# A change to a kernel

A Trainium2 kernel in raw Bass. Each change is traced through the code before it is run; then its result is given, and at the end why.

## The inputs

From the reference program:

~~~python
kernel_name = 'mk_flamingo_gated_d1_seqx_r8_9073a9'
~~~

The reference program's inputs, by name, type and shape:

~~~text
x: float32 [32, 64, 512]
ctx_4096: float32 [32, 64, 512]
g_xattn: float32 [1]
g_ffn: float32 [1]
L0_xattn_Wq: float32 [4096, 512]
L0_xattn_Wk: float32 [1024, 512]
L0_xattn_Wv: float32 [1024, 512]
L0_xattn_Wd: float32 [512, 4096]
L0_ffn_gate_w: float32 [1792, 512]
L0_ffn_gate_su: float32 [1792, 4]
L0_ffn_gate_sv: float32 [4, 512]
L0_ffn_up_w: float32 [1792, 512]
L0_ffn_up_su: float32 [1792, 4]
L0_ffn_up_sv: float32 [4, 512]
L0_ffn_down_w: float32 [512, 1792]
L0_ffn_down_su: float32 [512, 4]
L0_ffn_down_sv: float32 [4, 1792]
~~~

## The kernel

This version passes the check below. Parts that the changes do not touch are left out, as marked.

~~~python
from contextlib import ExitStack
import concourse.bass as bass
from concourse import mybir
F32 = mybir.dt.float32
F32R = mybir.dt.float32r
ALU = mybir.AluOpType
ACT = mybir.ActivationFunctionType
AX = mybir.AxisListType
ds = bass.ds
P = 128
B, S, D = 32, 64, 512
T = B * S
TT = T // P
KC = D // P
HKV, G, DK = 8, 4, 128
C = 256
NCH = T // C
CB = C // S
CT = C // P
NU = HKV * NCH
NORM = NU - NCH + 3
I = 1792
NJ = I // P
NP = 3 * NJ
FC = 512
NFC = T // FC
FT = FC // P
NIG = NJ // 2
R = 4
SCALE = float(DK) ** -0.5
MASKED = -3.0e38
EPS = 1e-5
def bass_flamingo_gated_block(nc, x, ctx_t, g_xattn, g_ffn, w1, wq, wd, wf, sf_l, sf_r, out):
    with ExitStack() as es:
        def sb(name, shape, dt=F32, stack=es):
            return stack.enter_context(nc.sbuf_tensor(name, shape, dt))
        def sem(name):
            return es.enter_context(nc.semaphore(name))
        kd = nc.dram_tensor("k_scratch", [HKV, NCH, P, C], F32).ap()
        vd = nc.dram_tensor("v_scratch", [HKV, NCH, P, CT, DK], F32).ap()
        ed = nc.dram_tensor("ffn_eff_scratch", [NP, P, D], F32).ap()
# ... lines 42 to 44 left out
        tg = sb("tg", [P, 2])
# ... lines 46 to 56 left out
        X = sb("X", [P, TT, D])
# ... lines 58 to 71 left out
        with ExitStack() as two:
            wq_hi = sb("wq_hi", [P, G, KC, DK], F32R, two)
            wq_lo = sb("wq_lo", [P, G, KC, DK], F32R, two)
            wq_raw = sb("wq_raw", [P, G, KC, DK], F32, two)
            k_sb = sb("k_sb", [P, C], F32, two)
            v_sb = sb("v_sb", [P, CT, DK], F32, two)
            q_sb = sb("q_sb", [P, CB, G, S], F32, two)
            prob = sb("prob", [P, CB * G // 2, S], F32, two)
            wd_hi = sb("wd_hi", [P, 2, G, D], F32R, two)
            wd_lo = sb("wd_lo", [P, 2, G, D], F32R, two)
            wd_raw = sb("wd_raw", [P, G, D], F32, two)
            e_raw = sb("e_raw", [P, D], F32, two)
            e_eff = sb("e_eff", [P, D], F32, two)
            e_l = sb("e_l", [R, 4, P], F32, two)
            e_r = sb("e_r", [R, 4, P], F32, two)
            pt_sb = sb("pt_sb", [P, CT, G * S], F32, two)
            o_hi = sb("o_hi", [P, G, C], F32R, two)
            o_lo = sb("o_lo", [P, G, C], F32R, two)
        with ExitStack() as three:
# ... lines 91 to 99 left out
            sb("over_wd_lo1", [P, G, D], F32, three)
            dn_hi = [sb(f"dn_hi{t}", [P, D], F32R, three) for t in range(2)]
            dn_lo = [sb(f"dn_lo{t}", [P, D], F32R, three) for t in range(2)]
            sb("over_ffn_pieces", [P, 9, D], F32, three)
            f_raw = [sb(f"f_raw{t}", [P, 3, D], F32, three) for t in range(2)]
        bank = [es.enter_context(nc.psum_tensor(f"bank{i}", [P, 512], F32)) for i in range(8)]
        d_x = sem("d_x")
        d_g = sem("d_g")
        d_w1 = [sem(f"d_w1_{n}") for n in range(8)]
        d_c = sem("d_c")
        d_ko = [sem(f"d_ko{n}") for n in range(4)]
        d_vo = [sem(f"d_vo{n}") for n in range(2)]
        d_k, d_v, d_wq, d_wd = sem("d_k"), sem("d_v"), sem("d_wq"), sem("d_wd")
        d_e, d_eo = sem("d_e"), sem("d_eo")
        d_f = [sem(f"d_f{t}") for t in range(2)]
        d_out = sem("d_out")
        g_const, g_pow, g_clo = sem("g_const"), sem("g_pow"), sem("g_clo")
# ... lines 117 to 123 left out
        p_q, p_s, p_pt, p_o, p_y, p_e = sem("p_q"), sem("p_s"), sem("p_pt"), sem("p_o"), sem("p_y"), sem("p_e")
        a_q, a_exp, a_pt, a_o, a_wq, a_wd = (sem("a_q"), sem("a_exp"), sem("a_pt"), sem("a_o"), sem("a_wq"),
                                             sem("a_wd"))
        v_add, v_max, v_sub, v_sum, v_inv, v_p = (sem("v_add"), sem("v_max"), sem("v_sub"), sem("v_sum"),
                                                  sem("v_inv"), sem("v_p"))
        v_o, v_y, v_e = sem("v_o"), sem("v_y"), sem("v_e")
        p_g, p_d = sem("p_g"), sem("p_d")
        a_s, a_d = sem("a_s"), sem("a_d")
        a_f = [sem(f"a_f{t}") for t in range(2)]
        v_m, v_d, v_yf = sem("v_m"), sem("v_d"), sem("v_yf")
        def f32(ap):
            return ap.bitcast(F32)
        def three_pass(eng, to, pairs):
            terms = [t for (ah, al), (bh, bl) in pairs for t in ((ah, bh), (ah, bl), (al, bh))]
            for n, (a, b) in enumerate(terms):
                last = eng.matmul(to, a, b, start=(n == 0), stop=(n == len(terms) - 1))
            return last
# ... lines 141 to 156 left out
        def ln_pow(g, m):
            g.wait_ge(v_eps, m + 1)
            g.tensor_tensor(rstd[:, :], veps[:, :], neg_half[:, :], ALU.pow).then_inc(g_pow, 1)
# ... lines 160 to 173 left out
        def ln_hi(a, tile, n, bk):
            a.wait_ge(p_xt, n + 1)
            a.activation(xt_hi[:, :, ds(tile * P, P)], bk[:, :].rearrange("p (k t) -> p k t", k=KC),
                         ACT.Copy).then_inc(a_xt, 1)
        def ln_lo(v, tile, n, bk):
            v.wait_ge(a_xt, n + 1)
            v.tensor_tensor(xt_lo[:, :, ds(tile * P, P)], bk[:, :].rearrange("p (k t) -> p k t", k=KC),
                            f32(xt_hi[:, :, ds(tile * P, P)]), ALU.subtract).then_inc(v_xt, 1)
        block = es.enter_context(nc.Block())
        @block.sync
        def _(sp):
            def load_c(c):
                sp.wait_ge(a_chi, c)
                sp.wait_ge(g_clo, c)
                sp.dma_start(c_raw[:, :, :], ctx_t[ds(c, 1)].rearrange("a p k t -> (a p) k t")).then_inc(d_c, 16)
            def store_kv(c):
                for n in range(4):
                    sp.wait_ge(a_k, 4 * c + n + 1)
                    sp.dma_start(kd.rearrange("h c p t -> c p h t")[ds(c, 1)].rearrange("a p h t -> (a p) h t")
                                 [:, 2 * n:2 * n + 2, :],
                                 k_st[:, 2 * n:2 * n + 2, :]).then_inc(d_ko[n], 16)
                for n in range(2):
                    sp.wait_ge(v_v, 4 * c + 2 * n + 2)
                    sp.dma_start(vd.rearrange("h c p t d -> c p h (t d)")[ds(c, 1)]
                                 .rearrange("a p h n -> (a p) h n")[:, 4 * n:4 * n + 4, :],
                                 v_st[:, n, :, :, :].rearrange("p h t d -> p h (t d)")).then_inc(d_vo[n], 16)
            def load_w1(n):
                sp.dma_start(w1_raw[:, 2 * n:2 * n + 2, :],
                             w1[2 * n:2 * n + 2].rearrange("n p d -> p n d")).then_inc(d_w1[n], 16)
# ... lines 203 to 205 left out
            load_c(1)
            for n in range(4, 8):
                load_w1(n)
            for n in range(4):
                sp.dma_start(X[:, 4 * n:4 * n + 4, :], x[4 * n:4 * n + 4].rearrange("n p d -> p n d")).then_inc(d_x, 16)
            sp.dma_start(graw[:, 0:1], g_xattn[None, :].to_broadcast([P, 1])).then_inc(d_g, 16)
            sp.dma_start(graw[:, 1:2], g_ffn[None, :].to_broadcast([P, 1])).then_inc(d_g, 16)
            with sp.Fori(0, NCH - 2) as c:
                load_c(c + 2)
                store_kv(c)
            store_kv(NCH - 2)
            def load_k(u):
                sp.dma_start(k_sb[:, :], kd.rearrange("h c p t -> (h c) p t")[ds(u, 1)]
                             .rearrange("a p t -> (a p) t")).then_inc(d_k, 16)
            def load_v(u):
                sp.dma_start(v_sb[:, :, :], vd.rearrange("h c p t d -> (h c) p t d")[ds(u, 1)]
                             .rearrange("a p t d -> (a p) t d")).then_inc(d_v, 16)
            def load_e(m):
                sp.dma_start(e_raw[:, :], wf[ds(m, 1)].rearrange("a p d -> (a p) d")).then_inc(d_e, 16)
                sp.dma_start(e_l[:, :, :], sf_l[ds(m, 1)].rearrange("a r s d -> (a r) s d")).then_inc(d_e, 16)
                sp.dma_start(e_r[:, :, :], sf_r[ds(m, 1)].rearrange("a r s d -> (a r) s d")).then_inc(d_e, 16)
            for n in range(4):
                sp.wait_ge(d_ko[n], 16 * (NCH - 1))
            for n in range(2):
                sp.wait_ge(d_vo[n], 16 * (NCH - 1))
            sp.wait_ge(p_k, 4 * NCH)
            load_k(0)
            load_v(0)
            store_kv(NCH - 1)
            sp.wait_ge(p_v, 4 * NCH)
            load_e(0)
            def unit_dmas(i, with_e, more_e):
                if with_e:
                    sp.wait_ge(v_e, i + 1)
                    sp.dma_start(ed[ds(i, 1)].rearrange("a p d -> (a p) d"), e_eff[:, :]).then_inc(d_eo, 16)
                    if more_e:
                        load_e(i + 1)
                sp.wait_ge(p_o, 2 * i)
                sp.dma_start(v_sb[:, :, :], vd.rearrange("h c p t d -> (h c) p t d")[ds(i, 1)]
                             .rearrange("a p t d -> (a p) t d")).then_inc(d_v, 16)
                sp.wait_ge(p_s, i + 1)
                load_k(i + 1)
            sp.wait_ge(v_e, 1)
            sp.dma_start(ed[0], e_eff[:, :]).then_inc(d_eo, 16)
            load_e(1)
            for n in range(4):
                sp.wait_ge(d_ko[n], 16 * NCH)
            for n in range(2):
                sp.wait_ge(d_vo[n], 16 * NCH)
            sp.wait_ge(p_s, 1)
            load_k(1)
            with sp.Fori(1, NP - 1) as i:
                unit_dmas(i, True, True)
            unit_dmas(NP - 1, True, False)
            def load_f(ig, t):
                sp.dma_start(f_raw[t][:, :, :], ed.rearrange("(j n) p d -> j p n d", n=3)[ds(2 * ig + t, 1)]
                             .rearrange("a p n d -> (a p) n d")).then_inc(d_f[t], 16)
            sp.wait_ge(d_eo, 16 * NP)
            for t in range(2):
                load_f(0, t)
            with sp.Fori(NP, NU - 1) as i:
                unit_dmas(i, False, False)
            sp.wait_ge(p_o, 2 * (NU - 1))
            load_v(NU - 1)
            with sp.Fori(1, NIG) as ig:
                for t in range(2):
                    sp.wait_ge(g_f[t], 3 * ig)
                    load_f(ig, t)
            with sp.Fori(0, NFC) as c:
                sp.wait_ge(v_yf, FT * ((NIG - 1) * NFC + c + 1))
                sp.dma_start(out[ds(FT * c, FT)].rearrange("n p d -> p n d"),
                             X[:, ds(FT * c, FT), :]).then_inc(d_out, 16)
            sp.wait_ge(d_out, 16 * NFC)
        @block.tensor
        def _(pe):
            pe.wait_ge(g_const, 6)
# ... lines 282 to 305 left out
            def transposes(m):
                for p in range(2):
                    ln_transpose(pe, 2 * m + p, p, bank[4 + p], 2)
# ... lines 309 to 321 left out
            def queries(u):
# ... lines 323 to 326 left out
                for e in range(G):
# ... lines 328 to 333 left out
                    if e % 2:
                        last.then_inc(p_q, 1)
            def effective(m):
                pe.wait_ge(d_e, 48 * (m + 1))
                if not (isinstance(m, int) and m == 0):
                    pe.wait_ge(v_e, m)
                for s in range(4):
                    last = pe.matmul(bank[3][:, s * P:(s + 1) * P], e_l[:, s, :], e_r[:, s, :], start=True, stop=True)
                last.then_inc(p_e, 1)
            def prob_transposes(u):
                pe.wait_ge(v_p, u + 1)
                for s in range(4):
                    last = pe.transpose(bank[2][:, s * P:(s + 1) * P],
                                        prob[:, 2 * s:2 * s + 2, :].rearrange("p b k -> p (b k)"), ident[:, :])
                last.then_inc(p_pt, 1)
            def output(u, t):
                if t == 0:
# ... lines 351 to 354 left out
                if not (isinstance(u, int) and u == 0):
                    pe.wait_ge(v_y, 2 * u + t - 1)
                three_pass(pe, bank[6 + t][:, :],
                           [((o_hi[:, e, t * P:(t + 1) * P], o_lo[:, e, t * P:(t + 1) * P]),
                             (wd_hi[:, ds(par, 1), e, :].rearrange("p a d -> p (a d)"),
                              wd_lo[:, ds(par, 1), e, :].rearrange("p a d -> p (a d)"))) for e in range(G)]
                           ).then_inc(p_y, 1)
            def weighted_values(u):
                pe.wait_ge(a_pt, u + 1)
                pe.wait_ge(d_v, 16 * (u + 1))
                if not (isinstance(u, int) and u == 0):
                    pe.wait_ge(v_o, 2 * u)
                for b in range(2):
                    for t in range(CT):
                        last = pe.matmul(bank[4 + b][:, t * 256:(t + 1) * 256], v_sb[b * S:(b + 1) * S, t, :],
                                         pt_sb[b * S:(b + 1) * S, t, :], start=True, stop=True)
                    last.then_inc(p_o, 1)
            def scores(u):
                pe.wait_ge(a_q, 2 * u + 2)
                pe.wait_ge(d_k, 16 * (u + 1))
                if not (isinstance(u, int) and u == 0):
                    pe.wait_ge(a_pt, u)
                for t in range(CT):
                    for e in range(2):
                        for b in range(2):
                            n = (t * 2 + e) * 2 + b
                            cb = 2 * t + b
                            last = pe.matmul(bank[2][:, n * S:(n + 1) * S],
                                             q_sb[:, cb, 2 * e:2 * e + 2, :].rearrange("p e s -> p (e s)"),
                                             k_sb[:, cb * S:(cb + 1) * S], start=True, stop=True)
                last.then_inc(p_s, 1)
            def step(i, with_e=False, norm_of=None):
                if not (isinstance(i, int) and i >= NU):
                    queries(i)
                if with_e:
                    effective(i)
                if norm_of is not None:
                    ln_transpose(pe, 2 * norm_of + TT, 0, bank[3], 1)
                output(i - 2, 0)
                if not (isinstance(i, int) and i > NU):
                    prob_transposes(i - 1)
                output(i - 2, 1)
                if norm_of is not None:
                    ln_transpose(pe, 2 * norm_of + TT + 1, 1, bank[3], 1)
                if not (isinstance(i, int) and i > NU):
                    weighted_values(i - 1)
                if not (isinstance(i, int) and i >= NU):
                    scores(i)
# ... lines 403 to 425 left out
            def gate_up(ig, c, t):
                u = NFC * ig + c
                if isinstance(ig, int) and ig == 0:
                    pe.wait_ge(a_xt, TT + FT * (c + 1))
                    pe.wait_ge(v_xt, TT + FT * (c + 1))
                pe.wait_ge(g_f[t], 3 * ig + 2)
                if not (isinstance(u, int) and u == 0):
                    pe.wait_ge(v_m, 2 * u + t - 1)
                at = ds(c * FC, FC)
                for n in range(2):
                    last = three_pass(pe, bank[2 * t + n][:, :],
                                      [((gu_hi[t][:, n, k, :], gu_lo[t][:, n, k, :]), (xt_hi[:, k, at], xt_lo[:, k, at]))
                                       for k in range(KC)])
                last.then_inc(p_g, 1)
            def down(ig, c, t):
# ... lines 441 to 443 left out
                for n in range(FT):
                    if t == 0 and not (isinstance(u, int) and u == 0):
                        pe.wait_ge(v_yf, FT * (u - 1) + n + 1)
                    for q, (a, w) in enumerate(((d_hi, dn_hi), (d_hi, dn_lo), (d_lo, dn_hi))):
                        last = pe.matmul(bank[4 + n][:, :], a[t][:, n * P:(n + 1) * P], w[t][:, :],
                                         start=(t == 0 and q == 0), stop=(t == 1 and q == 2))
                last.then_inc(p_d, 1)
            pe.wait_ge(a_q, 2 * NU)
            pe.wait_ge(a_pt, NU)
            gate_up(0, 0, 0)
            pe.wait_ge(v_o, 2 * NU)
            transposes(TT - 1)
            pe.wait_ge(v_y, 2 * NU)
            gate_up(0, 0, 1)
            pe.wait_ge(v_xt, 2 * TT)
            down(0, 0, 0)
            with pe.Fori(1, NFC) as c:
# ... lines 461 to 476 left out
        def _(a):
# ... lines 478 to 500 left out
            def norm_hi(m):
                for p in range(2):
                    ln_hi(a, 2 * m + p, 2 * m + p, bank[4 + p])
# ... lines 504 to 515 left out
            def split_queries(h):
                a.wait_ge(d_wq, 16 * (h + 1))
                if not (isinstance(h, int) and h == 0):
                    a.wait_ge(p_q, 2 * NCH * h)
                for e in range(G):
                    a.activation(wq_hi[:, e, :, :].rearrange("p k d -> p (k d)"),
                                 wq_raw[:, e, :, :].rearrange("p k d -> p (k d)"), ACT.Copy).then_inc(a_wq, 1)
# ... lines 523 to 527 left out
            def split_weights(h):
                split_queries(h)
                split_output(h)
            def queries_out(u):
                if not (isinstance(u, int) and u == 0):
                    a.wait_ge(p_s, u)
                for n in range(2):
                    a.wait_ge(p_q, 2 * u + n + 1)
                    a.activation(q_sb[:, :, 2 * n:2 * n + 2, :].rearrange("p b e s -> p e b s"),
                                 bank[n][:, :].rearrange("p (e b s) -> p e b s", e=2, b=CB),
                                 ACT.Copy).then_inc(a_q, 1)
            def exponentials(u):
                a.wait_ge(v_sub, u + 1)
                a.activation(prob[:, :, :], prob[:, :, :], ACT.Exp, scale=SCALE).then_inc(a_exp, 1)
            def probs_out(u):
                a.wait_ge(p_pt, u + 1)
                if not (isinstance(u, int) and u == 0):
                    a.wait_ge(p_o, 2 * u)
                a.activation(pt_sb[:, :, :].rearrange("p t k -> p (t k)"), bank[2][:, :], ACT.Copy).then_inc(a_pt, 1)
            def out_hi(u):
                if not (isinstance(u, int) and u == 0):
                    a.wait_ge(p_y, 2 * u)
                for b in range(2):
                    a.wait_ge(p_o, 2 * u + b + 1)
                    a.activation(o_hi[:, :, :].rearrange("p e (t b s) -> p b t e s", t=CT, b=2)[:, b],
                                 bank[4 + b][:, :].rearrange("p (t e s) -> p t e s", t=CT, e=G),
                                 ACT.Copy).then_inc(a_o, 1)
            def split_gu(ig, t):
                a.wait_ge(d_f[t], 16 * (ig + 1))
                if not (isinstance(ig, int) and ig == 0):
                    a.wait_ge(p_g, 2 * NFC * ig - 1 + t)
                for n in range(2):
                    a.activation(gu_hi[t][:, n, :, :].rearrange("p k d -> p (k d)"), f_raw[t][:, n, :],
                                 ACT.Copy).then_inc(a_f[t], 1)
            def split_dn(ig, t):
                if not (isinstance(ig, int) and ig == 0):
                    a.wait_ge(p_d, 2 * NFC * ig - 1 + t)
                a.activation(dn_hi[t][:, :], f_raw[t][:, 2, :], ACT.Copy).then_inc(a_f[t], 1)
            a.wait_ge(p_k, 4 * NCH)
            split_queries(0)
# ... lines 568 to 574 left out
                a.wait_ge(d_ko[n], 16 * NCH)
            for n in range(2):
                a.wait_ge(d_vo[n], 16 * NCH)
            def step(q, norm_of=None, norm_before=True):
                if not (isinstance(q, int) and q > NU + 1):
                    probs_out(q - 2)
                if norm_of is not None and norm_before:
                    ln_hi(a, 2 * norm_of - 1, 2 * norm_of - 1 + TT, bank[3])
                if not (isinstance(q, int) and q > NU + 1):
                    out_hi(q - 2)
                if not (isinstance(q, int) and q > NU):
                    exponentials(q - 1)
                if not (isinstance(q, int) and q >= NU):
                    queries_out(q)
                if norm_of is not None:
                    ln_hi(a, 2 * norm_of, 2 * norm_of + TT, bank[3])
# ... lines 591 to 611 left out
            def silu_and_hi(u, t):
                a.wait_ge(p_g, 2 * u + t + 1)
                if not (isinstance(u, int) and u == 0):
                    a.wait_ge(v_m, 2 * u + t - 1)
                a.activation(s_sb[t][:, :], bank[2 * t][:, :], ACT.Silu).then_inc(a_s, 1)
                a.wait_ge(v_m, 2 * u + t + 1)
                if not (isinstance(u, int) and u == 0):
                    a.wait_ge(p_d, 2 * u + t - 1)
                a.activation(d_hi[t][:, :], d_sb[t][:, :], ACT.Copy).then_inc(a_d, 1)
            def group(ig, first, last):
                for c in (0, None, NFC - 1):
                    if c is None:
                        with a.Fori(1, NFC - 1) as c:
                            for t in range(2):
                                silu_and_hi(NFC * ig + c, t)
                        continue
                    for t in range(2):
                        silu_and_hi(NFC * ig + c, t)
                        if c == 0 and t == 0 and first:
                            norm_hi_last()
                        if c == 0 and not first:
                            split_dn(ig, t)
                        if c == NFC - 1 and not last:
                            split_gu(ig + 1, t)
            def norm_hi_last():
                for p in range(2):
                    ln_hi(a, TT - 2 + p, 2 * TT - 2 + p, bank[4 + p])
# ... lines 639 to 643 left out
        def _(v):
# ... lines 645 to 659 left out
            def values_out(c, first):
                for n in range(4):
                    half, t = n // 2, n % 2
                    v.wait_ge(p_v, 4 * c + n + 1)
                    if not first:
                        v.wait_ge(d_vo[half], 16 * c)
                    v.tensor_copy(v_st[:, half, :, t, :], bank[2 + t][:, :].rearrange("p (h d) -> p h d", h=4))\
                     .then_inc(v_v, 1)
            def norm(tile, m):
                ln_stats(v, tile, m)
                ln_apply(v, tile, m)
            def norm_lo(m):
                for p in range(2):
                    ln_lo(v, 2 * m + p, 2 * m + p, bank[4 + p])
            values_out(0, True)
            v.wait_ge(d_x, 64)
            norm(0, 0)
            values_out(1, False)
            with v.Fori(2, NCH) as c:
                norm_lo(c - 2)
                values_out(c, False)
# ... lines 681 to 684 left out
            def masked_minus_max(u):
                v.wait_ge(p_s, u + 1)
                if not (isinstance(u, int) and u == 0):
                    v.wait_ge(p_pt, u)
                v.tensor_tensor(prob[:, :, :], bank[2][:, :].rearrange("p (n k) -> p n k", k=S),
                                mask[:, :].rearrange("p (o k) -> p o k", o=1).broadcast_to(rows),
                                ALU.add).then_inc(v_add, 1)
                v.wait_ge(v_add, u + 1)
                v.tensor_reduce(row_max[:, :], prob[:, :, :], AX.X, ALU.max).then_inc(v_max, 1)
                v.wait_ge(v_max, u + 1)
                v.tensor_tensor(prob[:, :, :], prob[:, :, :],
                                row_max[:, :].rearrange("p (n o) -> p n o", o=1).broadcast_to(rows),
                                ALU.subtract).then_inc(v_sub, 1)
            def normalised(u):
                v.wait_ge(a_exp, u + 1)
                v.tensor_reduce(row_sum[:, :], prob[:, :, :], AX.X, ALU.add).then_inc(v_sum, 1)
                v.wait_ge(v_sum, u + 1)
                v.reciprocal(row_inv[:, :], row_sum[:, :]).then_inc(v_inv, 1)
                v.wait_ge(v_inv, u + 1)
                v.tensor_tensor(prob[:, :, :], prob[:, :, :],
                                row_inv[:, :].rearrange("p (n o) -> p n o", o=1).broadcast_to(rows),
                                ALU.mult).then_inc(v_p, 1)
            def effective(m):
                v.wait_ge(p_e, m + 1)
                if not (isinstance(m, int) and m == 0):
                    v.wait_ge(d_eo, 16 * m)
                v.tensor_tensor(e_eff[:, :], bank[3][:, :], e_raw[:, :], ALU.mult).then_inc(v_e, 1)
            def out_lo(u):
                if not (isinstance(u, int) and u == 0):
                    v.wait_ge(p_y, 2 * u)
                for b in range(2):
                    v.wait_ge(a_o, 2 * u + b + 1)
                    part = [o[:, :, :].rearrange("p e (t b s) -> p b t e s", t=CT, b=2)[:, b] for o in (o_lo, o_hi)]
                    v.tensor_tensor(part[0], bank[4 + b][:, :].rearrange("p (t e s) -> p t e s", t=CT, e=G),
                                    f32(part[1]), ALU.subtract).then_inc(v_o, 1)
            def add_to_x(u):
                for t in range(CT):
                    v.wait_ge(p_y, 2 * u + t + 1)
                    at = X[:, ds(CT * (u % NCH) + t, 1), :].rearrange("p a d -> p (a d)")
                    v.scalar_tensor_tensor(at, bank[6 + t][:, :], tg[:, 0:1], at, ALU.mult, ALU.add).then_inc(v_y, 1)
            def step(i, with_e=False, norm_of=None, pair=None):
                if not (isinstance(i, int) and i > NU):
                    masked_minus_max(i - 1)
                    normalised(i - 1)
                if with_e:
                    effective(i)
                if norm_of is not None:
                    ln_lo(v, 2 * norm_of, 2 * norm_of + TT, bank[3])
                add_to_x(i - 2)
                if norm_of is not None:
                    ln_lo(v, 2 * norm_of + 1, 2 * norm_of + 1 + TT, bank[3])
                if not (isinstance(i, int) and i > NU):
                    out_lo(i - 1)
                if pair is not None:
                    v.wait_ge(v_y, 2 * (i - 1))
                    norm(2 * pair, pair + NCH)
            v.wait_ge(a_tanh, 1)
            effective(0)
            masked_minus_max(0)
            norm_lo(NCH - 1)
            normalised(0)
            effective(1)
            out_lo(0)
            with v.Fori(2, NP) as i:
                step(i, True)
            with v.Fori(NP, NORM - 1) as i:
                step(i)
            step(NORM - 1, pair=0)
# ... lines 753 to 756 left out
            def product(u, t):
                first = isinstance(u, int) and u == 0
                v.wait_ge(a_s, 2 * u + t + 1)
                if not first:
                    v.wait_ge(v_d, 2 * u + t - 1)
                v.tensor_tensor(d_sb[t][:, :], bank[2 * t + 1][:, :], s_sb[t][:, :], ALU.mult).then_inc(v_m, 1)
                v.wait_ge(a_d, 2 * u + t + 1)
                if not first:
                    v.wait_ge(p_d, 2 * u + t - 1)
                v.tensor_tensor(d_lo[t][:, :], d_sb[t][:, :], f32(d_hi[t][:, :]), ALU.subtract).then_inc(v_d, 1)
            def add_ffn(u):
                v.wait_ge(p_d, 2 * u + 2)
                for n in range(FT):
                    at = X[:, ds(FT * (u % NFC) + n, 1), :].rearrange("p a d -> p (a d)")
                    v.scalar_tensor_tensor(at, bank[4 + n][:, :], tg[:, 1:2], at, ALU.mult, ALU.add).then_inc(v_yf, 1)
            product(0, 0)
            for p in range(2):
# ... lines 774 to 790 left out
            def clo(c, p):
                g.wait_ge(a_chi, c + 1)
                g.tensor_tensor(c_lo[p][:, :, :], c_raw[:, :, :], f32(c_hi[p][:, :, :]), ALU.subtract).then_inc(g_clo, 1)
# ... lines 794 to 803 left out
            def load_queries(h):
                g.dma_start(wq_raw[:, :, :, :].rearrange("p e k d -> p (e k d)"),
                            wq[ds(h, 1)].rearrange("a p n -> (a p) n")).then_inc(d_wq, 16)
            def load_output(h):
                g.dma_start(wd_raw[:, :, :].rearrange("p e d -> p (e d)"),
                            wd[ds(h, 1)].rearrange("a p n -> (a p) n")).then_inc(d_wd, 16)
# ... lines 810 to 852 left out
def kernel(**inputs):
# ... lines 854 to 863 left out
    up = [K4(a[f"L0_ffn_{n}_w"].T).reshape(KC, P, NJ, P).transpose(2, 1, 0, 3).reshape(NJ, P, D) for n in ("gate", "up")]
    down = a["L0_ffn_down_w"].T.reshape(NJ, P, D)
    wf = np.stack([*up, down], 1).reshape(NP, P, D)
    left = [np.broadcast_to(a[f"L0_ffn_{n}_sv"].reshape(1, R, KC, P), (NJ, R, KC, P)) for n in ("gate", "up")]
    right = [np.broadcast_to(a[f"L0_ffn_{n}_su"].T.reshape(R, NJ, 1, P).transpose(1, 0, 2, 3), (NJ, R, KC, P))
             for n in ("gate", "up")]
    left.append(np.broadcast_to(a["L0_ffn_down_sv"].reshape(R, NJ, 1, P).transpose(1, 0, 2, 3), (NJ, R, KC, P)))
    right.append(np.broadcast_to(a["L0_ffn_down_su"].T.reshape(1, R, KC, P), (NJ, R, KC, P)))
    arrays = {
        "x": a["x"].reshape(TT, P, D), "ctx_t": ctx, "g_xattn": a["g_xattn"], "g_ffn": a["g_ffn"],
        "w1": np.concatenate([wk, wv]), "wq": wq, "wd": wd, "wf": wf,
        "sf_l": np.stack(left, 1).reshape(NP, R, KC, P), "sf_r": np.stack(right, 1).reshape(NP, R, KC, P),
    }
    arrays = {k: np.ascontiguousarray(v) for k, v in arrays.items()}
    nc = bacc.Bacc("TRN2", target_bir_lowering=False, num_devices=1)
    args = [nc.dram_tensor(f"in_{k}", v.shape, F32, kind="ExternalInput").ap() for k, v in arrays.items()]
    out = nc.dram_tensor("out", [TT, P, D], F32, kind="ExternalOutput").ap()
# ... lines 881 to 884 left out
~~~

## The check

Each version is built for the chip and then run in the instruction-level simulator with its race detector on. The run must end, and the outputs must be finite and agree with the reference within bounds. A version can fail by a data race, a semaphore race, a deadlock, NaN or inf, wrong values, a read of memory that it has not written, or a refusal by the build. The simulator fills memory that was never written with NaN and refuses most reads of bytes that still belong to an earlier tile.

## Change 1, to the kernel above

~~~diff
--- before.py
+++ after.py
@@ -74,7 +74,7 @@
             wq_lo = sb("wq_lo", [P, G, KC, DK], F32R, two)
             wq_raw = sb("wq_raw", [P, G, KC, DK], F32, two)
             k_sb = sb("k_sb", [P, C], F32, two)
-            v_sb = sb("v_sb", [P, CT, DK], F32, two)
+            v_raw = sb("v_raw", [P, CT, DK], F32, two)
             q_sb = sb("q_sb", [P, CB, G, S], F32, two)
             prob = sb("prob", [P, CB * G // 2, S], F32, two)
             wd_hi = sb("wd_hi", [P, 2, G, D], F32R, two)
@@ -82,9 +82,14 @@
             wd_raw = sb("wd_raw", [P, G, D], F32, two)
             e_raw = sb("e_raw", [P, D], F32, two)
             e_eff = sb("e_eff", [P, D], F32, two)
-            e_l = sb("e_l", [R, 4, P], F32, two)
-            e_r = sb("e_r", [R, 4, P], F32, two)
-            pt_sb = sb("pt_sb", [P, CT, G * S], F32, two)
+            el_raw = sb("el_raw", [P, P], F32, two)
+            er_raw = sb("er_raw", [P, D], F32, two)
+            el = sb("el", [P, P], F32R, two)
+            er = sb("er", [P, D], F32R, two)
+            pt_hi = sb("pt_hi", [P, CT, G * S], F32R, two)
+            pt_lo = sb("pt_lo", [P, CT, G * S], F32R, two)
+            v_hi = sb("v_hi", [P, CT, DK], F32R, two)
+            v_lo = sb("v_lo", [P, CT, DK], F32R, two)
             o_hi = sb("o_hi", [P, G, C], F32R, two)
             o_lo = sb("o_lo", [P, G, C], F32R, two)
         with ExitStack() as three:
@@ -100,8 +105,9 @@
             sb("over_wd_lo1", [P, G, D], F32, three)
             dn_hi = [sb(f"dn_hi{t}", [P, D], F32R, three) for t in range(2)]
             dn_lo = [sb(f"dn_lo{t}", [P, D], F32R, three) for t in range(2)]
-            sb("over_ffn_pieces", [P, 9, D], F32, three)
-            f_raw = [sb(f"f_raw{t}", [P, 3, D], F32, three) for t in range(2)]
+            f_raw = [sb(f"f_raw{t}", [P, 3, D], F32, three) for t in range(1)]
+            sb("over_attention_2", [P, 34, P], F32, three)
+            f_raw.append(sb("f_raw1", [P, 3, D], F32, three))
         bank = [es.enter_context(nc.psum_tensor(f"bank{i}", [P, 512], F32)) for i in range(8)]
         d_x = sem("d_x")
         d_g = sem("d_g")
@@ -110,7 +116,7 @@
         d_ko = [sem(f"d_ko{n}") for n in range(4)]
         d_vo = [sem(f"d_vo{n}") for n in range(2)]
         d_k, d_v, d_wq, d_wd = sem("d_k"), sem("d_v"), sem("d_wq"), sem("d_wd")
-        d_e, d_eo = sem("d_e"), sem("d_eo")
+        d_e, d_eo, d_lr = sem("d_e"), sem("d_eo"), sem("d_lr")
         d_f = [sem(f"d_f{t}") for t in range(2)]
         d_out = sem("d_out")
         g_const, g_pow, g_clo = sem("g_const"), sem("g_pow"), sem("g_clo")
@@ -126,11 +132,14 @@
                                              sem("a_wd"))
         v_add, v_max, v_sub, v_sum, v_inv, v_p = (sem("v_add"), sem("v_max"), sem("v_sub"), sem("v_sum"),
                                                   sem("v_inv"), sem("v_p"))
-        v_o, v_y, v_e = sem("v_o"), sem("v_y"), sem("v_e")
-        p_g, p_d = sem("p_g"), sem("p_d")
+        v_o, v_y, v_e, v_lr = sem("v_o"), sem("v_y"), sem("v_e"), sem("v_lr")
+        a_v, v_vl, v_pt = sem("a_v"), sem("v_vl"), sem("v_pt")
+        p_g, p_d, p_yf = sem("p_g"), sem("p_d"), sem("p_yf")
         a_s, a_d = sem("a_s"), sem("a_d")
         a_f = [sem(f"a_f{t}") for t in range(2)]
         v_m, v_d, v_yf = sem("v_m"), sem("v_d"), sem("v_yf")
+        def d_used(eng, u, t):
+            eng.wait_ge(p_d if t == 0 else p_yf, u if t == 0 else FT * u)
         def f32(ap):
             return ap.bitcast(F32)
         def three_pass(eng, to, pairs):
@@ -186,12 +195,13 @@
                 sp.wait_ge(a_chi, c)
                 sp.wait_ge(g_clo, c)
                 sp.dma_start(c_raw[:, :, :], ctx_t[ds(c, 1)].rearrange("a p k t -> (a p) k t")).then_inc(d_c, 16)
-            def store_kv(c):
+            def store_k(c):
                 for n in range(4):
                     sp.wait_ge(a_k, 4 * c + n + 1)
                     sp.dma_start(kd.rearrange("h c p t -> c p h t")[ds(c, 1)].rearrange("a p h t -> (a p) h t")
                                  [:, 2 * n:2 * n + 2, :],
                                  k_st[:, 2 * n:2 * n + 2, :]).then_inc(d_ko[n], 16)
+            def store_v(c):
                 for n in range(2):
                     sp.wait_ge(v_v, 4 * c + 2 * n + 2)
                     sp.dma_start(vd.rearrange("h c p t d -> c p h (t d)")[ds(c, 1)]
@@ -206,24 +216,30 @@
             load_c(1)
             for n in range(4, 8):
                 load_w1(n)
+            load_c(2)
+            store_k(0)
             for n in range(4):
                 sp.dma_start(X[:, 4 * n:4 * n + 4, :], x[4 * n:4 * n + 4].rearrange("n p d -> p n d")).then_inc(d_x, 16)
             sp.dma_start(graw[:, 0:1], g_xattn[None, :].to_broadcast([P, 1])).then_inc(d_g, 16)
             sp.dma_start(graw[:, 1:2], g_ffn[None, :].to_broadcast([P, 1])).then_inc(d_g, 16)
-            with sp.Fori(0, NCH - 2) as c:
+            store_v(0)
+            with sp.Fori(1, NCH - 2) as c:
                 load_c(c + 2)
-                store_kv(c)
-            store_kv(NCH - 2)
+                store_k(c)
+                store_v(c)
+            store_k(NCH - 2)
+            store_v(NCH - 2)
             def load_k(u):
                 sp.dma_start(k_sb[:, :], kd.rearrange("h c p t -> (h c) p t")[ds(u, 1)]
                              .rearrange("a p t -> (a p) t")).then_inc(d_k, 16)
             def load_v(u):
-                sp.dma_start(v_sb[:, :, :], vd.rearrange("h c p t d -> (h c) p t d")[ds(u, 1)]
+                sp.dma_start(v_raw[:, :, :], vd.rearrange("h c p t d -> (h c) p t d")[ds(u, 1)]
                              .rearrange("a p t d -> (a p) t d")).then_inc(d_v, 16)
             def load_e(m):
                 sp.dma_start(e_raw[:, :], wf[ds(m, 1)].rearrange("a p d -> (a p) d")).then_inc(d_e, 16)
-                sp.dma_start(e_l[:, :, :], sf_l[ds(m, 1)].rearrange("a r s d -> (a r) s d")).then_inc(d_e, 16)
-                sp.dma_start(e_r[:, :, :], sf_r[ds(m, 1)].rearrange("a r s d -> (a r) s d")).then_inc(d_e, 16)
+            def load_lr(m):
+                sp.dma_start(el_raw[:, :], sf_l[ds(m, 1)].rearrange("a p d -> (a p) d")).then_inc(d_lr, 16)
+                sp.dma_start(er_raw[:, :], sf_r[ds(m, 1)].rearrange("a p d -> (a p) d")).then_inc(d_lr, 16)
             for n in range(4):
                 sp.wait_ge(d_ko[n], 16 * (NCH - 1))
             for n in range(2):
@@ -231,30 +247,29 @@
             sp.wait_ge(p_k, 4 * NCH)
             load_k(0)
             load_v(0)
-            store_kv(NCH - 1)
+            store_k(NCH - 1)
+            store_v(NCH - 1)
             sp.wait_ge(p_v, 4 * NCH)
+            load_lr(0)
             load_e(0)
-            def unit_dmas(i, with_e, more_e):
-                if with_e:
+            def unit_dmas(i, e_now, e_next):
+                if e_next:
+                    sp.wait_ge(v_lr, 5 * i + 5)
+                    load_lr(i + 1)
+                if e_now:
                     sp.wait_ge(v_e, i + 1)
                     sp.dma_start(ed[ds(i, 1)].rearrange("a p d -> (a p) d"), e_eff[:, :]).then_inc(d_eo, 16)
-                    if more_e:
-                        load_e(i + 1)
-                sp.wait_ge(p_o, 2 * i)
-                sp.dma_start(v_sb[:, :, :], vd.rearrange("h c p t d -> (h c) p t d")[ds(i, 1)]
-                             .rearrange("a p t d -> (a p) t d")).then_inc(d_v, 16)
+                if e_next:
+                    load_e(i + 1)
+                sp.wait_ge(v_vl, i + 1)
+                load_v(i + 1)
                 sp.wait_ge(p_s, i + 1)
                 load_k(i + 1)
-            sp.wait_ge(v_e, 1)
-            sp.dma_start(ed[0], e_eff[:, :]).then_inc(d_eo, 16)
-            load_e(1)
             for n in range(4):
                 sp.wait_ge(d_ko[n], 16 * NCH)
             for n in range(2):
                 sp.wait_ge(d_vo[n], 16 * NCH)
-            sp.wait_ge(p_s, 1)
-            load_k(1)
-            with sp.Fori(1, NP - 1) as i:
+            with sp.Fori(0, NP - 1) as i:
                 unit_dmas(i, True, True)
             unit_dmas(NP - 1, True, False)
             def load_f(ig, t):
@@ -265,17 +280,18 @@
                 load_f(0, t)
             with sp.Fori(NP, NU - 1) as i:
                 unit_dmas(i, False, False)
-            sp.wait_ge(p_o, 2 * (NU - 1))
-            load_v(NU - 1)
             with sp.Fori(1, NIG) as ig:
                 for t in range(2):
                     sp.wait_ge(g_f[t], 3 * ig)
                     load_f(ig, t)
-            with sp.Fori(0, NFC) as c:
+            with sp.Fori(0, NFC - 1) as c:
                 sp.wait_ge(v_yf, FT * ((NIG - 1) * NFC + c + 1))
                 sp.dma_start(out[ds(FT * c, FT)].rearrange("n p d -> p n d"),
                              X[:, ds(FT * c, FT), :]).then_inc(d_out, 16)
-            sp.wait_ge(d_out, 16 * NFC)
+            for n in range(TT - FT, TT):
+                sp.wait_ge(v_yf, FT * (NIG - 1) * NFC + n + 1)
+                sp.dma_start(out[n], X[:, n, :]).then_inc(d_out, 16)
+            sp.wait_ge(d_out, 16 * (NFC - 1 + FT))
         @block.tensor
         def _(pe):
             pe.wait_ge(g_const, 6)
@@ -334,12 +350,10 @@
                     if e % 2:
                         last.then_inc(p_q, 1)
             def effective(m):
-                pe.wait_ge(d_e, 48 * (m + 1))
+                pe.wait_ge(v_lr, 5 * m + 5)
                 if not (isinstance(m, int) and m == 0):
                     pe.wait_ge(v_e, m)
-                for s in range(4):
-                    last = pe.matmul(bank[3][:, s * P:(s + 1) * P], e_l[:, s, :], e_r[:, s, :], start=True, stop=True)
-                last.then_inc(p_e, 1)
+                pe.matmul(bank[3][:, :], el[:, :], er[:, :], start=True, stop=True).then_inc(p_e, 1)
             def prob_transposes(u):
                 pe.wait_ge(v_p, u + 1)
                 for s in range(4):
@@ -361,19 +375,21 @@
                            ).then_inc(p_y, 1)
             def weighted_values(u):
                 pe.wait_ge(a_pt, u + 1)
-                pe.wait_ge(d_v, 16 * (u + 1))
+                pe.wait_ge(v_pt, u + 1)
+                pe.wait_ge(v_vl, u + 1)
                 if not (isinstance(u, int) and u == 0):
                     pe.wait_ge(v_o, 2 * u)
-                for b in range(2):
-                    for t in range(CT):
-                        last = pe.matmul(bank[4 + b][:, t * 256:(t + 1) * 256], v_sb[b * S:(b + 1) * S, t, :],
-                                         pt_sb[b * S:(b + 1) * S, t, :], start=True, stop=True)
-                    last.then_inc(p_o, 1)
+                for t in range(CT):
+                    for q, (vv, pp) in enumerate(((v_hi, pt_hi), (v_hi, pt_lo), (v_lo, pt_hi))):
+                        for b in range(2):
+                            last = pe.matmul(bank[4 + b][:, t * 256:(t + 1) * 256], vv[b * S:(b + 1) * S, t, :],
+                                             pp[b * S:(b + 1) * S, t, :], start=(q == 0), stop=(q == 2))
+                last.then_inc(p_o, 1)
             def scores(u):
                 pe.wait_ge(a_q, 2 * u + 2)
                 pe.wait_ge(d_k, 16 * (u + 1))
                 if not (isinstance(u, int) and u == 0):
-                    pe.wait_ge(a_pt, u)
+                    pe.wait_ge(v_pt, u)
                 for t in range(CT):
                     for e in range(2):
                         for b in range(2):
@@ -447,9 +463,12 @@
                     for q, (a, w) in enumerate(((d_hi, dn_hi), (d_hi, dn_lo), (d_lo, dn_hi))):
                         last = pe.matmul(bank[4 + n][:, :], a[t][:, n * P:(n + 1) * P], w[t][:, :],
                                          start=(t == 0 and q == 0), stop=(t == 1 and q == 2))
-                last.then_inc(p_d, 1)
+                    if t == 1:
+                        last.then_inc(p_yf, 1)
+                if t == 0:
+                    last.then_inc(p_d, 1)
             pe.wait_ge(a_q, 2 * NU)
-            pe.wait_ge(a_pt, NU)
+            pe.wait_ge(v_pt, NU)
             gate_up(0, 0, 0)
             pe.wait_ge(v_o, 2 * NU)
             transposes(TT - 1)
@@ -539,16 +558,21 @@
             def exponentials(u):
                 a.wait_ge(v_sub, u + 1)
                 a.activation(prob[:, :, :], prob[:, :, :], ACT.Exp, scale=SCALE).then_inc(a_exp, 1)
-            def probs_out(u):
+            def probs_hi(u):
                 a.wait_ge(p_pt, u + 1)
                 if not (isinstance(u, int) and u == 0):
-                    a.wait_ge(p_o, 2 * u)
-                a.activation(pt_sb[:, :, :].rearrange("p t k -> p (t k)"), bank[2][:, :], ACT.Copy).then_inc(a_pt, 1)
+                    a.wait_ge(p_o, u)
+                a.activation(pt_hi[:, :, :].rearrange("p t k -> p (t k)"), bank[2][:, :], ACT.Copy).then_inc(a_pt, 1)
+            def values_hi(u):
+                a.wait_ge(d_v, 16 * (u + 1))
+                if not (isinstance(u, int) and u == 0):
+                    a.wait_ge(p_o, u)
+                a.activation(v_hi[:, :, :], v_raw[:, :, :], ACT.Copy).then_inc(a_v, 1)
             def out_hi(u):
                 if not (isinstance(u, int) and u == 0):
                     a.wait_ge(p_y, 2 * u)
+                a.wait_ge(p_o, u + 1)
                 for b in range(2):
-                    a.wait_ge(p_o, 2 * u + b + 1)
                     a.activation(o_hi[:, :, :].rearrange("p e (t b s) -> p b t e s", t=CT, b=2)[:, b],
                                  bank[4 + b][:, :].rearrange("p (t e s) -> p t e s", t=CT, e=G),
                                  ACT.Copy).then_inc(a_o, 1)
@@ -561,7 +585,7 @@
                                  ACT.Copy).then_inc(a_f[t], 1)
             def split_dn(ig, t):
                 if not (isinstance(ig, int) and ig == 0):
-                    a.wait_ge(p_d, 2 * NFC * ig - 1 + t)
+                    d_used(a, NFC * ig, t)
                 a.activation(dn_hi[t][:, :], f_raw[t][:, 2, :], ACT.Copy).then_inc(a_f[t], 1)
             a.wait_ge(p_k, 4 * NCH)
             split_queries(0)
@@ -575,14 +599,16 @@
                 a.wait_ge(d_ko[n], 16 * NCH)
             for n in range(2):
                 a.wait_ge(d_vo[n], 16 * NCH)
+            values_hi(0)
             def step(q, norm_of=None, norm_before=True):
                 if not (isinstance(q, int) and q > NU + 1):
-                    probs_out(q - 2)
+                    probs_hi(q - 2)
                 if norm_of is not None and norm_before:
                     ln_hi(a, 2 * norm_of - 1, 2 * norm_of - 1 + TT, bank[3])
                 if not (isinstance(q, int) and q > NU + 1):
                     out_hi(q - 2)
                 if not (isinstance(q, int) and q > NU):
+                    values_hi(q - 1)
                     exponentials(q - 1)
                 if not (isinstance(q, int) and q >= NU):
                     queries_out(q)
@@ -616,7 +642,7 @@
                 a.activation(s_sb[t][:, :], bank[2 * t][:, :], ACT.Silu).then_inc(a_s, 1)
                 a.wait_ge(v_m, 2 * u + t + 1)
                 if not (isinstance(u, int) and u == 0):
-                    a.wait_ge(p_d, 2 * u + t - 1)
+                    d_used(a, u, t)
                 a.activation(d_hi[t][:, :], d_sb[t][:, :], ACT.Copy).then_inc(a_d, 1)
             def group(ig, first, last):
                 for c in (0, None, NFC - 1):
@@ -672,9 +698,9 @@
                 for p in range(2):
                     ln_lo(v, 2 * m + p, 2 * m + p, bank[4 + p])
             values_out(0, True)
+            values_out(1, False)
             v.wait_ge(d_x, 64)
             norm(0, 0)
-            values_out(1, False)
             with v.Fori(2, NCH) as c:
                 norm_lo(c - 2)
                 values_out(c, False)
@@ -706,9 +732,31 @@
                                 ALU.mult).then_inc(v_p, 1)
             def effective(m):
                 v.wait_ge(p_e, m + 1)
+                v.wait_ge(d_e, 16 * (m + 1))
                 if not (isinstance(m, int) and m == 0):
                     v.wait_ge(d_eo, 16 * m)
                 v.tensor_tensor(e_eff[:, :], bank[3][:, :], e_raw[:, :], ALU.mult).then_inc(v_e, 1)
+            def split_lr(m):
+                v.wait_ge(d_lr, 32 * (m + 1))
+                if not (isinstance(m, int) and m == 0):
+                    v.wait_ge(p_e, m)
+                v.tensor_copy(el[:, :], el_raw[:, :]).then_inc(v_lr, 1)
+                v.tensor_copy(er[:, :], er_raw[:, :]).then_inc(v_lr, 1)
+                v.wait_ge(v_lr, 5 * m + 2)
+                for to, raw, at in ((el, el_raw, slice(64, 128)), (er, er_raw, slice(32, 64)),
+                                    (er, er_raw, slice(96, 128))):
+                    v.tensor_tensor(to[at, :], raw[at, :], f32(to[at, :]), ALU.subtract).then_inc(v_lr, 1)
+            def probs_lo(u):
+                v.wait_ge(a_pt, u + 1)
+                if not (isinstance(u, int) and u == 0):
+                    v.wait_ge(p_o, u)
+                v.tensor_tensor(pt_lo[:, :, :].rearrange("p t k -> p (t k)"), bank[2][:, :],
+                                f32(pt_hi[:, :, :]).rearrange("p t k -> p (t k)"), ALU.subtract).then_inc(v_pt, 1)
+            def values_lo(u):
+                v.wait_ge(a_v, u + 1)
+                if not (isinstance(u, int) and u == 0):
+                    v.wait_ge(p_o, u)
+                v.tensor_tensor(v_lo[:, :, :], v_raw[:, :, :], f32(v_hi[:, :, :]), ALU.subtract).then_inc(v_vl, 1)
             def out_lo(u):
                 if not (isinstance(u, int) and u == 0):
                     v.wait_ge(p_y, 2 * u)
@@ -717,12 +765,11 @@
                     part = [o[:, :, :].rearrange("p e (t b s) -> p b t e s", t=CT, b=2)[:, b] for o in (o_lo, o_hi)]
                     v.tensor_tensor(part[0], bank[4 + b][:, :].rearrange("p (t e s) -> p t e s", t=CT, e=G),
                                     f32(part[1]), ALU.subtract).then_inc(v_o, 1)
-            def add_to_x(u):
-                for t in range(CT):
-                    v.wait_ge(p_y, 2 * u + t + 1)
-                    at = X[:, ds(CT * (u % NCH) + t, 1), :].rearrange("p a d -> p (a d)")
-                    v.scalar_tensor_tensor(at, bank[6 + t][:, :], tg[:, 0:1], at, ALU.mult, ALU.add).then_inc(v_y, 1)
-            def step(i, with_e=False, norm_of=None, pair=None):
+            def add_to_x(u, t):
+                v.wait_ge(p_y, 2 * u + t + 1)
+                at = X[:, ds(CT * (u % NCH) + t, 1), :].rearrange("p a d -> p (a d)")
+                v.scalar_tensor_tensor(at, bank[6 + t][:, :], tg[:, 0:1], at, ALU.mult, ALU.add).then_inc(v_y, 1)
+            def step(i, with_e=False, e_next=False, norm_of=None, pair=None):
                 if not (isinstance(i, int) and i > NU):
                     masked_minus_max(i - 1)
                     normalised(i - 1)
@@ -730,23 +777,37 @@
                     effective(i)
                 if norm_of is not None:
                     ln_lo(v, 2 * norm_of, 2 * norm_of + TT, bank[3])
-                add_to_x(i - 2)
+                add_to_x(i - 2, 0)
+                if not (isinstance(i, int) and i > NU):
+                    probs_lo(i - 1)
+                add_to_x(i - 2, 1)
                 if norm_of is not None:
                     ln_lo(v, 2 * norm_of + 1, 2 * norm_of + 1 + TT, bank[3])
                 if not (isinstance(i, int) and i > NU):
                     out_lo(i - 1)
+                if not (isinstance(i, int) and i >= NU):
+                    values_lo(i)
+                if e_next:
+                    split_lr(i + 1)
                 if pair is not None:
                     v.wait_ge(v_y, 2 * (i - 1))
                     norm(2 * pair, pair + NCH)
             v.wait_ge(a_tanh, 1)
+            split_lr(0)
             effective(0)
+            split_lr(1)
             masked_minus_max(0)
             norm_lo(NCH - 1)
             normalised(0)
             effective(1)
+            values_lo(0)
+            probs_lo(0)
             out_lo(0)
-            with v.Fori(2, NP) as i:
-                step(i, True)
+            values_lo(1)
+            split_lr(2)
+            with v.Fori(2, NP - 1) as i:
+                step(i, True, True)
+            step(NP - 1, True)
             with v.Fori(NP, NORM - 1) as i:
                 step(i)
             step(NORM - 1, pair=0)
@@ -762,11 +823,11 @@
                 v.tensor_tensor(d_sb[t][:, :], bank[2 * t + 1][:, :], s_sb[t][:, :], ALU.mult).then_inc(v_m, 1)
                 v.wait_ge(a_d, 2 * u + t + 1)
                 if not first:
-                    v.wait_ge(p_d, 2 * u + t - 1)
+                    d_used(v, u, t)
                 v.tensor_tensor(d_lo[t][:, :], d_sb[t][:, :], f32(d_hi[t][:, :]), ALU.subtract).then_inc(v_d, 1)
             def add_ffn(u):
-                v.wait_ge(p_d, 2 * u + 2)
                 for n in range(FT):
+                    v.wait_ge(p_yf, FT * u + n + 1)
                     at = X[:, ds(FT * (u % NFC) + n, 1), :].rearrange("p a d -> p (a d)")
                     v.scalar_tensor_tensor(at, bank[4 + n][:, :], tg[:, 1:2], at, ALU.mult, ALU.add).then_inc(v_yf, 1)
             product(0, 0)
@@ -864,15 +925,20 @@
     up = [K4(a[f"L0_ffn_{n}_w"].T).reshape(KC, P, NJ, P).transpose(2, 1, 0, 3).reshape(NJ, P, D) for n in ("gate", "up")]
     down = a["L0_ffn_down_w"].T.reshape(NJ, P, D)
     wf = np.stack([*up, down], 1).reshape(NP, P, D)
-    left = [np.broadcast_to(a[f"L0_ffn_{n}_sv"].reshape(1, R, KC, P), (NJ, R, KC, P)) for n in ("gate", "up")]
-    right = [np.broadcast_to(a[f"L0_ffn_{n}_su"].T.reshape(R, NJ, 1, P).transpose(1, 0, 2, 3), (NJ, R, KC, P))
-             for n in ("gate", "up")]
-    left.append(np.broadcast_to(a["L0_ffn_down_sv"].reshape(R, NJ, 1, P).transpose(1, 0, 2, 3), (NJ, R, KC, P)))
-    right.append(np.broadcast_to(a["L0_ffn_down_su"].T.reshape(1, R, KC, P), (NJ, R, KC, P)))
+    su, sv = ({n: a[f"L0_ffn_{n}_{x}"] for n in ("gate", "up", "down")} for x in ("su", "sv"))
+    left, right = np.zeros((NJ, 3, 4, 32, P), np.float32), np.zeros((NJ, 3, 4, 32, KC, P), np.float32)
+    for n, name in enumerate(("gate", "up", "down")):
+        for s in range(KC):
+            rows = slice(R * s, R * s + R)
+            at_j = (su if name != "down" else {"down": sv["down"].T})[name].T.reshape(R, NJ, P).transpose(1, 0, 2)
+            at_s = (sv[name] if name != "down" else su["down"].T).reshape(R, KC, P)[:, s]
+            l, r = (at_s[None], at_j) if name != "down" else (at_j, at_s[None])
+            left[:, n, :, rows] = l[:, None]
+            right[:, n, :, rows, s] = r[:, None]
     arrays = {
         "x": a["x"].reshape(TT, P, D), "ctx_t": ctx, "g_xattn": a["g_xattn"], "g_ffn": a["g_ffn"],
         "w1": np.concatenate([wk, wv]), "wq": wq, "wd": wd, "wf": wf,
-        "sf_l": np.stack(left, 1).reshape(NP, R, KC, P), "sf_r": np.stack(right, 1).reshape(NP, R, KC, P),
+        "sf_l": left.reshape(NP, P, P), "sf_r": right.reshape(NP, P, D),
     }
     arrays = {k: np.ascontiguousarray(v) for k, v in arrays.items()}
     nc = bacc.Bacc("TRN2", target_bir_lowering=False, num_devices=1)
~~~

### Trace

1. Hunks in order.
   - `v_sb` becomes `v_raw`. `e_l`, `e_r` and `pt_sb` give way to `el_raw`, `er_raw`, `el`, `er`, `pt_hi`, `pt_lo`, `v_hi`, `v_lo`.
   - In stack `three`, `f_raw0` moves below a filler of 34 × 512 bytes and `f_raw1` follows it.
   - New semaphores are `d_lr`, `v_lr`, `a_v`, `v_vl`, `v_pt`, `p_yf`; the helper is `d_used`.
   - SP: `store_kv` is split, `load_c(2)` and `store_k(0)` precede the X loads, `load_lr` is added, `unit_dmas` is recast, and the last output chunk is stored tile by tile.
   - PE: `effective` is one matmul on bank 3. `weighted_values` is three-pass on banks 4 and 5, with one `p_o` per unit. `down` counts `p_d` for t=0 and `p_yf` for t=1.
   - ACT: `probs_hi`, `values_hi`, `out_hi`, `split_dn`.
   - DVE: `split_lr`, `probs_lo`, `values_lo`, `add_to_x(u, t)`, and a new order in `step`.
   - Host: block-diagonal factors.

2. Overlay bytes of `two`. `wq_*` ends at 24576, `k_sb` 25600, `v_raw` 26624, `q_sb` 30720, `prob` 32768, `wd_hi/lo` 65536, `wd_raw` 73728, `e_raw` 75776, `e_eff` 77824. Then `el_raw` 78336, `er_raw` 80384, `el` 80896, `er` 82944, `pt_hi` 84992, `pt_lo` 87040, `v_hi` 88064, `v_lo` 89088, `o_hi` 93184, `o_lo` 97280. The old end was 92160, and 73728 + 9·2048 = 92160, so the old filler places `dn_*` over `wd_raw`, ending at 73728. Now `f_raw0` is 73728–79872, the filler 17408 bytes reaches 97280, and `f_raw1` ends at 103424. The old end was 104448, so space shrinks.

3. Does `load_f(0, 0)` hit live data while attention still runs? It covers `e_raw`, `e_eff`, `el_raw` and part of `er_raw`. SP waits `d_eo >= 16*NP`. That follows `v_e` 42, which follows `p_e` 42, which follows `v_lr` 210, so every read is ordered before it.

4. Do the new buffers overwrite first-stage data? Its layout (lines 58–71) is left out. `load_lr(0)` lands within the old `e_l`/`e_r` bytes (77824–81920), after `p_v >= 4*NCH`. DVE writes `er` up to 82944, 1024 bytes beyond the old factor buffers, ordered by `d_lr` behind the same wait. `pt_hi`, `v_hi` and everything after follow ACT's `d_ko`/`d_vo` waits, and the DVE writes of `pt_lo` and `v_lo` follow `a_pt` and `a_v`. The 1024 bytes cannot be decided from the printed lines.

5. Factor split. `v_lr` rises 2 + 3 = 5 per m. m=0 waits 2 and PE waits 5; m=1 waits 7 and 10; m=41 waits 207 and 210. Row groups: `el` is hi, hi, lo, lo and `er` is hi, lo, hi, lo, which is the full product. Slices start at 32, 64 and 96, with both inputs in one quadrant. Rewriting waits `p_e >= m`; reloading waits `v_lr >= 5*i+5`. `d_lr` has one pair outstanding and is waited at 32(m+1).

6. Host shapes. `left[:, n, :, rows]` is (14,4,4,128), fed (1,1,4,128) or (14,1,4,128). `right[..., rows, s]` has the same shape. Reshapes give (42,128,128) and (42,128,512). For down, the double transpose yields `sv` as (R,NJ,P), and `su.T` supplies the column side, as before. Unused rows are zero. Values agree.

7. SP against DVE, first trip: i=0 waits `v_lr` 5, loads lr(1), waits `v_e` 1, stores, loads e(1), waits `v_vl` 1 and `p_s` 1. DVE runs split 0, effective 0, split 1, and `masked_minus_max(0)`, then effective 1 and `values_lo(0)`, where the own wait of `values_hi(0)` for `a_v` 1 is only `d_v` 16, behind ACT's earlier waits. No cycle. Last factor trip: i=40 loads 41. `unit_dmas(41, True, False)` loads no factor, and `step(NP-1, True)` splits none. V loads end with `load_v(63)` at i=62.

8. Can `probs_lo(i-1)` inside DVE step i form a ring? At i=20 it waits `a_pt` 20, from ACT step 21 `probs_hi(19)`. That needs `p_pt` 20 (from `v_p` 20, earlier in DVE step 20) and `p_o` 19. ACT step 20 finishes with `queries_out(20)`, and PE runs `queries(20)` first. `values_lo(20)` waits `a_v` 21. ACT reaches it after `out_hi(19)`, whose `p_o` 20 needs `v_pt` 20 and `v_vl` 20, both given. `d_v` 16·21 needs `v_vl` 20. Nothing closes back. With `norm_of`, the second transpose on bank 3 is read by ACT only after `probs_hi`, so that order also runs.

9. The unseen DVE lines 753–756 matter: the guard `i >= NU` acts only for a Python int. A dynamic trip at i=64 would wait for `a_v` 65, which never comes. The loop bound is left out, so no fault can be claimed.

10. Banks 4/5. For t=0, q=0 starts and q=1,2 accumulate over columns 0–255. Then t=1 starts, clearing the bank's bits after the first group has ended. The Trainium skill's PSUM page says a start clears bits and not data, so columns 0–255 survive. Row groups b=0 and b=1 use different banks. The last matmul alone raises `p_o`; the TensorE page states that matmuls complete in program order. Bank 2 is read by ACT, then by DVE after `a_pt`, and `scores` waits `v_pt`.

11. Reuse of `v_raw`: `load_v(i+1)` waits `v_vl >= i+1`, behind `a_v`. `v_hi`, `v_lo`, `pt_hi`, `pt_lo` are rewritten only after `p_o >= u`. All writers exist under the new names before the first read.

12. FFN counts. Old p_d waits `2*u+t-1` mean down(u-1,t). `d_used` waits `p_d >= u` or `p_yf >= 4u`; for u=1 these are 1 and 4. `add_ffn` waits 4u+n+1 and touches bank 4+n only. The store of tile n waits `16*(NIG-1)+n+1`, which is the right count, and `d_out` totals 16·7. GpSimd waits in `ffn_lo` are left out.

13. Start of the kernel. X and gate loads now follow `load_c(2)` (`a_chi` 2, `g_clo` 2) and `a_k` 1–4. DVE needs X only after both `values_out` calls; `values_out(1)` needs `store_v(0)`, which follows non-waiting X loads. ACT's tanh place and GpSimd's `ln_pow(0)` place are left out; were either ahead of chunk 1, a ring would arise. The DVE reorder fits chunk 1 running ahead of the norm.

14. Weighing. No printed line shows a fault. The riskiest new access is the load of `f_raw0` over the factor buffers, closed by `sp.wait_ge(d_eo, 16 * NP)`. The remaining doubt is a hang through the unseen order at the start or the DVE loop bound, and the 1024 bytes of `er`. The forecast is a pass.

Verdict before the run: it passes the check (chance of passing: 77 in 100).

### Result

The version passed the check.

## Why change 1 passed

A near version failed with a data race:

~~~text
RaceCondition: Single-core race (core 0)
READ(e_raw) without proper synchronization with prior op WRITE(e_raw) that updates d_e to 16, but this READ only waited on d_e >= 0. The prior op is SDMA packets on HWDGE queue of SP (qSPDynamicHW) engines 0,1,2,3,4,5,6,7,8,9,10,11,12,13,14,15 (#74 on engine 0).
Prior Instruction I-175 :  SP DMACopy out=[dt.float32@e_raw_set:[[512, 128], [1, 512]]] in=[dt.float32@in_wf_set:[[512, 128], [1, 512]]] queue=qSPDynamicHW mode=Copy oob_is_err=True cce_op=AluOpType.bypass single_packet=False ant_dge_precooked=True  update:S[d_e]+=16
[cut]
~~~

From that version to this one:

~~~diff
--- before.py
+++ after.py
@@ -733,4 +733,5 @@
             def effective(m):
                 v.wait_ge(p_e, m + 1)
+                v.wait_ge(d_e, 16 * (m + 1))
                 if not (isinstance(m, int) and m == 0):
                     v.wait_ge(d_eo, 16 * m)
~~~

The easiest thing to lose was the order between the `e_raw` load and the DVE multiply. In the old kernel PE ran `pe.wait_ge(d_e, 48 * (m + 1))`, which covered `e_raw`, `e_l` and `e_r`. DVE's `v.wait_ge(p_e, m + 1)` therefore implied that `e_raw` had landed.

After the change PE waits `v_lr`, which stems from `d_lr` and covers only the factors. `load_e` now raises `d_e` by 16 per trip, on a path PE no longer waits for. The new line `v.wait_ge(d_e, 16 * (m + 1))` in DVE's `effective` restores the order: 16 for m=0, 32 for m=1, 672 for m=41. The other direction is held by `sp.wait_ge(v_e, i + 1)` before `load_e(i + 1)`.

The near version differs only in lacking that line. Its message names I-175, the SP copy `in_wf` to `e_raw` that brings `d_e` to 16, and a READ of `e_raw` that "only waited on d_e >= 0". The reader's instruction is cut; it is likely the `tensor_tensor` in `effective`. `load_lr(0)` being issued before `load_e(0)` does not help. The Trainium skill's DMA page says that a shared queue does not order completions and that the full semaphore increment does. The rule applied comes from the message and that page.

The trace in hindsight. The forecast was right. The trace nevertheless missed the central risk: no step mentions `d_e`. Step 5 follows `d_lr` and `v_lr`, and step 7 mentions the e loads but not the DVE wait for them. Step 14 ranks the `f_raw0` overlay as riskiest, closed by `sp.wait_ge(d_eo, 16 * NP)`. That closure holds, but it is another hazard.

Steps 4, 9, 12 and 13 left doubts on unprinted lines: the 1024 bytes of `er`, the DVE loop bound, the GpSimd waits in `ffn_lo`, and the tanh and `ln_pow` order. The pass settles these for the simulator only; the chip was not run.

To carry over. When a change splits one DMA semaphore and moves a consumer's wait to another engine's output, list every buffer the old count covered and find the wait that now orders each reader, including readers covered only transitively.
